# A change to a kernel

A Trainium2 kernel in Tile for eight cores. Each change is traced through the code before it is run; then its result is given, and at the end why.

## The inputs

From the reference program:

~~~python
kernel_name = 'mk_rec_standalone_d1_rec_r8_3d0e9f'
_drawn_inputs = setup_float32
def setup_float32(seed: int=0):
    np.random.seed(seed)
    _w = jnp.asarray
    def _rec_inputs():
        import jax
        import jax.numpy as jnp
        _rk = jax.random.key(0)
        r_inputs = -0.000520686 + 1.00062 * jax.random.normal(jax.random.fold_in(_rk, 1), (512, 256), jnp.float32)
        return r_inputs
    r_inputs = _rec_inputs()
    def _L0_rec_setup():
        import jax, jax.numpy as jnp
        import numpy as np
        NUM_FIELDS = 32
        EMBED_DIM = 64
        CIN_UNITS = [128, 128, 128]
        BATCH = 1024
        key = jax.random.key(0)
        ks = jax.random.split(key, 9)
        inputs = jax.random.normal(ks[0], (BATCH, NUM_FIELDS * EMBED_DIM), dtype=jnp.float32)
        W1 = jax.random.normal(ks[1], (CIN_UNITS[0], NUM_FIELDS * NUM_FIELDS), dtype=jnp.float32) * 0.02
        b1 = jax.random.normal(ks[2], (CIN_UNITS[0],), dtype=jnp.float32) * 0.02
        W2 = jax.random.normal(ks[3], (CIN_UNITS[1], NUM_FIELDS * CIN_UNITS[0]), dtype=jnp.float32) * 0.02
        b2 = jax.random.normal(ks[4], (CIN_UNITS[1],), dtype=jnp.float32) * 0.02
        W3 = jax.random.normal(ks[5], (CIN_UNITS[2], NUM_FIELDS * CIN_UNITS[1]), dtype=jnp.float32) * 0.02
        b3 = jax.random.normal(ks[6], (CIN_UNITS[2],), dtype=jnp.float32) * 0.02
        fc_W = jax.random.normal(ks[7], (1, sum(CIN_UNITS)), dtype=jnp.float32) * 0.02
        fc_b = jax.random.normal(ks[8], (1,), dtype=jnp.float32) * 0.02
        return {'inputs': inputs, 'W1': W1, 'b1': b1, 'W2': W2, 'b2': b2, 'W3': W3, 'b3': b3, 'fc_W': fc_W, 'fc_b': fc_b}
    _L0_rec_all = _L0_rec_setup()
    _L0_rec_in = {k: v for k, v in _L0_rec_all.items() if k in ('W1', 'b1', 'W2', 'b2', 'W3', 'b3', 'fc_W', 'fc_b')}
    del _L0_rec_all
    return {'r_inputs': r_inputs, 'L0_rec_W1': _L0_rec_in['W1'], 'L0_rec_b1': _L0_rec_in['b1'], 'L0_rec_W2': _L0_rec_in['W2'], 'L0_rec_b2': _L0_rec_in['b2'], 'L0_rec_W3': _L0_rec_in['W3'], 'L0_rec_b3': _L0_rec_in['b3'], 'L0_rec_fc_W': _L0_rec_in['fc_W'], 'L0_rec_fc_b': _L0_rec_in['fc_b']}
def setup_float32(seed=0):
    import zlib
    import numpy as np
    out = dict(_drawn_inputs(seed))
    spreads = {}
    factors = {}
    for name, (base, spread) in spreads.items():
        noise = np.random.default_rng([zlib.crc32(name.encode()), seed]).standard_normal(out[name].shape)
        drawn = base * np.exp(spread * noise) if base else spread * noise
        out[name] = jnp.asarray(drawn.astype(out[name].dtype))
    for name, factor in factors.items():
        out[name] = (out[name] * factor).astype(out[name].dtype)
    return out
def setup_inputs():
    return {k: jnp.asarray(v).astype(jnp.bfloat16) for k, v in setup_float32(0).items()}
~~~

## The kernel

This version passes the check below.

~~~python
import struct
from concourse import mybir
BF = mybir.dt.bfloat16
F32 = mybir.dt.float32
ALU = mybir.AluOpType
ACTF = mybir.ActivationFunctionType
ENG = mybir.EngineType
GROUPS = [list(range(8))]
ONE_PAIR = struct.unpack("f", struct.pack("I", 0x3F803F80))[0]
def input_shard_spec():
    m = ("core_a", "core_b", "hbm")
    return {
        "r_inputs": (m, None),
        "L0_rec_W1": (None, m),
        "L0_rec_W2": (None, m),
        "L0_rec_W3": (None, m),
    }
def kernel(tc, ins, outs):
    nc = tc.nc
    x, w1, w2, w3 = (ins[k] for k in ("r_inputs", "L0_rec_W1", "L0_rec_W2", "L0_rec_W3"))
    fcw, fcb = ins["L0_rec_fc_W"], ins["L0_rec_fc_b"]
    b1, b2, b3 = ins["L0_rec_b1"], ins["L0_rec_b2"], ins["L0_rec_b3"]
    with (
        tc.sbuf_pool(name="sb", bufs=1) as sb,
        tc.psum_pool(name="psA", bufs=4) as psA,
        tc.psum_pool(name="ps", bufs=1) as ps,
        nc.allow_non_contiguous_dma(reason="small vectors"),
        tc.manual_schedule(engines={ENG.PE, ENG.DVE, ENG.Activation, ENG.SP, ENG.Pool}),
    ):
        w3s = sb.tile([128, 4, 128], BF, name="w3s")
        w2s = sb.tile([128, 4, 128], BF, name="w2s")
        w1s = sb.tile([128, 128], BF, name="w1s")
        B = sb.tile([128, 512], BF, name="B")
        ones = sb.tile([128, 128], BF, name="ones")
        idn_t = sb.tile([128, 128], BF, name="idn_t")
        E = sb.tile([128, 6, 4, 32], BF, name="E")
        ad = [sb.tile([128, 512], BF, name=f"a{t}") for t in (6, 7)]
        fcc = sb.tile([128, 3], BF, name="fcc")
        b1b = sb.tile([128, 128], BF, name="b1b")
        b2c = sb.tile([128, 1], BF, name="b2c")
        b3c = sb.tile([128, 1], BF, name="b3c")
        X0e = sb.tile([128, 512], BF, name="X0e")
        LB = sb.tile([128, 129], BF, name="LB")
        dm = sb.tile([128, 512], BF, name="dm")
        x1 = sb.tile([128, 4, 129], F32, name="x1")
        sel = sb.tile([128, 2], F32, name="sel")
        v3m = sb.tile([128, 4], BF, name="v3m")
        v3t = sb.tile([128, 8, 4], BF, name="v3t")
        w1m = sb.tile([128, 128], BF, name="w1m")
        w1t = sb.tile([128, 8, 128], BF, name="w1t")
        cm = sb.tile([128, 256], BF, name="cm")
        C = sb.tile([128, 8, 128], BF, name="C")
        fcbb = sb.tile([2, 1], BF, name="fcbb")
        fcbf = sb.tile([2, 1], F32, name="fcbf")
        ym = sb.tile([2, 4], BF, name="ym")
        ya = sb.tile([2, 8, 4], BF, name="ya")
        ysum = sb.tile([128, 4], F32, name="ysum")
        junk = sb.tile([128, 4, 129], BF, name="junk")
        idn = idn_t[:]
        xv = x.rearrange("(b h4) (hh d) -> (h4 hh) b d", b=8, hh=4)
        nc.gpsimd.dma_start(out=fcc[:], in_=fcw.rearrange("a (j p) -> p (a j)", p=128))
        nc.sync.dma_start(out=X0e[0:32, :].rearrange("p (b d) -> p b d", b=8), in_=xv)
        nc.sync.dma_start(out=w3s[:].rearrange("p a b -> p (a b)"), in_=w3[:, :])
        nc.sync.dma_start(out=w1s[:], in_=w1[:, :])
        nc.sync.dma_start(out=w2s[:].rearrange("p a b -> p (a b)"), in_=w2[:, :])
        nc.vector.memset(ones[:].bitcast(F32), ONE_PAIR)
        nc.gpsimd.affine_select(out=idn, in_=ones[:], pattern=[[-1, 128]], compare_op=ALU.is_equal,
                                fill=0.0, base=0, channel_multiplier=1)
        nc.gpsimd.dma_start(out=b2c[:], in_=b2.rearrange("(p a) -> p a", a=1))
        nc.gpsimd.dma_start(out=b3c[:], in_=b3.rearrange("(p a) -> p a", a=1))
        nc.vector.memset(dm[:], 0.0)
        nc.scalar.activation(junk[0:1, 0, 0:1], dm[0:1, 0:1], ACTF.Copy)
        nc.vector.memset(LB[:], 0.0)
        nc.sync.dma_start(out=b1b[:], in_=b1.rearrange("(a p) -> a p", a=1).to_broadcast([128, 128]))
        for t, a in ((6, ad[0]), (7, ad[1])):
            nc.sync.dma_start(out=a[:], in_=X0e[4 * t:4 * t + 4, :].unsqueeze(1).to_broadcast([4, 32, 512]))
            if t == 6:
                nc.sync.dma_start(out=LB[32:33, 0:128], in_=fcw[0:1, 0:128])
                nc.sync.dma_start(out=fcbb[:], in_=fcb.rearrange("(p a) -> p a", a=1).to_broadcast([2, 1]))
        nc.vector.memset(x1[:, :, 128:129], 1.0)
        nc.vector.memset(sel[:], 0.0)
        nc.vector.memset(sel[0:64, 0:1], 1.0)
        nc.vector.memset(sel[64:128, 1:2], 1.0)
        nc.vector.memset(X0e[32:64, :].bitcast(F32), ONE_PAIR)
        nc.vector.memset(X0e[64:128, :].bitcast(F32), ONE_PAIR)
        nc.vector.tensor_copy(E[:, 0:4].rearrange("p t h g -> p (t h) g"),
                              idn[:, 0:16].unsqueeze(2).to_broadcast([128, 16, 32]))
        nc.scalar.activation(E[:, 4:6].rearrange("p t h g -> p (t h) g"),
                             idn[:, 16:24].unsqueeze(2).to_broadcast([128, 8, 32]), ACTF.Copy)
        x1ps = ps.tile([128, 4, 128], F32, name="x1ps")
        misc = ps.tile([128, 64], F32, name="misc")
        cps = ps.tile([128, 256], F32, name="cps")
        wps = ps.tile([128, 128], BF, name="w")
        def warm(n, cols=512):
            for _ in range(n):
                nc.tensor.matmul(x1ps[:].rearrange("p a b -> p (a b)")[:, 0:cols], dm[:, 0:128], dm[:, 0:cols],
                                 start=True, stop=True)
        with tc.collective(replica_groups=GROUPS, sems=5,
                           shared_outs=[v3t[:], w1t[:], C[:], LB[0:32, 0:128], ya[:]]) as cc:
            sv, sw, sc, sl, sy = cc.sems
            XX = [sb.tile([128, 512], BF, name=f"xx{t}") for t in range(8)]
            def rep(t):
                A = psA.tile([128, 512], F32, name="A")
                nc.tensor.matmul(A[:], E[:, t].rearrange("p a b -> p (a b)"), X0e[:], start=True, stop=True)
                return A
            def copy_a(t, A):
                a = sb.tile([128, 512], BF, name=f"a{t}")
                nc.scalar.activation(a[:], A[:], ACTF.Copy)
                return a
            def square(t, a, eng=None):
                (eng or nc.vector).tensor_mul(XX[t][:], a[:], B[:])
            warm(3)
            nc.tensor.matmul(x1ps[:].rearrange("p a b -> p (a b)"), dm[:, 0:128], dm[:], start=True, stop=False)
            A0 = rep(0)
            A1 = rep(1)
            nc.vector.tensor_copy(B[0:32, :], X0e[0:32, :])
            nc.scalar.activation(B[64:96, :], X0e[0:32, :], ACTF.Copy)
            nc.vector.tensor_copy(B[32:64, :], X0e[0:32, :])
            nc.vector.tensor_copy(B[96:128, :], X0e[0:32, :])
            for i in range(4):
                nc.tensor.matmul(misc[:, i:i + 1], w3s[:, i, :], fcc[:, 2:3], start=True, stop=True)
            nc.scalar.activation(v3m[:], misc[:, 0:4], ACTF.Copy)
            iv = cc.remote_dma_broadcast_einops(v3t[:], v3m[:], remote_sem=sv, repeat="R p f -> S p R f")
            cc.wait_inc(sv, iv, acquire=[v3t[:]])
            V3 = v3t[:].rearrange("p r f -> p (r f)")
            nc.tensor.transpose(wps[:], w1s[:], idn)
            nc.scalar.activation(w1m[:], wps[:], ACTF.Copy)
            iw = cc.remote_dma_broadcast_einops(w1t[:], w1m[:], remote_sem=sw, repeat="R p f -> S p R f")
            cc.wait_inc(sw, iw, acquire=[w1t[:]])
            square(0, A0)
            A2 = rep(2)
            A3 = rep(3)
            square(1, A1)
            a2 = copy_a(2, A2)
            a3 = copy_a(3, A3)
            square(2, a2)
            A4 = rep(4)
            for i in range(4):
                nc.tensor.matmul(cps[32 * i:32 * i + 32, 0:128], V3, w2s[:, i, :], start=True, stop=True,
                                 tile_position=(0, 32 * i))
            for i in range(4):
                nc.tensor.matmul(cps[32 * i:32 * i + 32, 128:256], fcc[:, 1:2].to_broadcast([128, 32]), w2s[:, i, :],
                                 start=True, stop=True, tile_position=(0, 32 * i))
            nc.tensor.matmul(misc[0:32, 8:9], V3, b2c[:], start=True, stop=True)
            nc.tensor.matmul(misc[32:33, 8:9], fcc[:, 1:2], b2c[:], start=True, stop=False)
            nc.tensor.matmul(misc[32:33, 8:9], fcc[:, 2:3], b3c[:], start=False, stop=True)
            nc.scalar.activation(cm[:], cps[:], ACTF.Copy)
            ic = cc.remote_dma_broadcast_einops(C[:], cm[:, 0:128], remote_sem=sc, repeat="R p f -> S p R f")
            cc.wait_inc(sc, ic, acquire=[C[:]])
            il = cc.remote_dma_broadcast_einops(LB[0:32, 0:128], cm[0:128:32, 128:256], remote_sem=sl,
                                                repeat="R h m -> S (R h) m")
            cc.wait_inc(sl, il, acquire=[LB[0:32, 0:128]])
            A5 = rep(5)
            nc.gpsimd.tensor_mul(XX[6][:], ad[0][:], B[:])
            square(4, A4)
            a5 = copy_a(5, A5)
            square(3, a3)
            square(5, a5)
            square(7, ad[1])
            nc.scalar.activation(LB[0:33, 128:129], misc[0:33, 8:9], ACTF.Copy)
            blk = [slice(128 * k, 128 * k + 128) for k in range(4)]
            for t in (0, 1, 2, 4, 3, 5, 7, 6):
                for k in range(4):
                    nc.tensor.matmul(x1ps[:, k], XX[t][:, blk[k]], w1t[:, t], start=False, stop=t == 6 and k == 3)
            nc.vector.tensor_add(x1[:, :, 0:128], x1ps[:], b1b[:].unsqueeze(1).to_broadcast([128, 4, 128]))
            dps = [psA.tile([128, 129], F32, name="A") for _ in range(4)]
            for k in range(4):
                nc.tensor.matmul(dps[k][:], X0e[:, blk[k]], LB[:, 0:129], start=True, stop=False)
                for t in range(8):
                    nc.tensor.matmul(dps[k][:, 0:128], XX[t][:, blk[k]], C[:, t], start=False, stop=t == 7)
                nc.vector.scalar_tensor_tensor(junk[:, k], dps[k][:], 1.0, x1[:, k], ALU.mult, ALU.mult,
                                               accum_out=ysum[:, k:k + 1])
            nc.vector.tensor_copy(fcbf[:], fcbb[:])
            nc.tensor.matmul(misc[0:2, 32:36], sel[:], ysum[:], start=True, stop=True)
            nc.vector.tensor_scalar(ym[:], misc[0:2, 32:36], fcbf[:], None, ALU.add)
            iy = cc.remote_dma_broadcast_einops(ya[:], ym[:], remote_sem=sy, repeat="R p f -> S p R f")
            cc.wait_inc(sy, iy, acquire=[ya[:]])
        nc.sync.dma_start(out=outs[0].rearrange("(r k i) a -> i (r k a)", r=8, k=4),
                          in_=ya[:].rearrange("p r k -> p (r k)"))
~~~

## The check

Each version is built for the chip and then run in the instruction-level simulator with its race detector on. The run must end, and the outputs must be finite and agree with the reference within bounds. A version can fail by a data race, a semaphore race, a deadlock, NaN or inf, wrong values, a read of memory that it has not written, or a refusal by the build. The simulator fills memory that was never written with NaN and refuses most reads of bytes that still belong to an earlier tile. Tile gives a tile its slot at its first write; tiles of one tag take their slots in the order in which the code first writes them, while other ready work may be reordered; a deadlock over slots is found when the kernel is built.

## Change 1, to the kernel above

~~~diff
--- before.py
+++ after.py
@@ -22,9 +22,10 @@
     b1, b2, b3 = ins["L0_rec_b1"], ins["L0_rec_b2"], ins["L0_rec_b3"]
     with (
         tc.sbuf_pool(name="sb", bufs=1) as sb,
-        tc.psum_pool(name="psA", bufs=4) as psA,
+        tc.psum_pool(name="psA", bufs=5) as psA,
         tc.psum_pool(name="ps", bufs=1) as ps,
         nc.allow_non_contiguous_dma(reason="small vectors"),
+        nc.allow_low_precision(reason="the last sum rounds to the output's type"),
         tc.manual_schedule(engines={ENG.PE, ENG.DVE, ENG.Activation, ENG.SP, ENG.Pool}),
     ):
         w3s = sb.tile([128, 4, 128], BF, name="w3s")
@@ -33,7 +34,12 @@
         B = sb.tile([128, 512], BF, name="B")
         ones = sb.tile([128, 128], BF, name="ones")
         idn_t = sb.tile([128, 128], BF, name="idn_t")
-        E = sb.tile([128, 6, 4, 32], BF, name="E")
+        E = sb.tile([128, 2, 4, 32], BF, name="E")
+        EW = sb.tile([128, 4, 32], BF, name="EW")
+        X0p = sb.tile([128, 512], BF, name="X0p")
+        yb = sb.tile([128, 4, 32], F32, name="yb")
+        yt0 = sb.tile([128, 65], F32, name="yt0")
+        yt1 = sb.tile([128, 2, 33], F32, name="yt1")
         ad = [sb.tile([128, 512], BF, name=f"a{t}") for t in (6, 7)]
         fcc = sb.tile([128, 3], BF, name="fcc")
         b1b = sb.tile([128, 128], BF, name="b1b")
@@ -43,18 +49,15 @@
         LB = sb.tile([128, 129], BF, name="LB")
         dm = sb.tile([128, 512], BF, name="dm")
         x1 = sb.tile([128, 4, 129], F32, name="x1")
-        sel = sb.tile([128, 2], F32, name="sel")
         v3m = sb.tile([128, 4], BF, name="v3m")
         v3t = sb.tile([128, 8, 4], BF, name="v3t")
         w1m = sb.tile([128, 128], BF, name="w1m")
         w1t = sb.tile([128, 8, 128], BF, name="w1t")
         cm = sb.tile([128, 256], BF, name="cm")
         C = sb.tile([128, 8, 128], BF, name="C")
-        fcbb = sb.tile([2, 1], BF, name="fcbb")
-        fcbf = sb.tile([2, 1], F32, name="fcbf")
-        ym = sb.tile([2, 4], BF, name="ym")
-        ya = sb.tile([2, 8, 4], BF, name="ya")
-        ysum = sb.tile([128, 4], F32, name="ysum")
+        fcbb = sb.tile([128, 1], BF, name="fcbb")
+        ym = sb.tile([128, 2], BF, name="ym")
+        ya = sb.tile([4, 8, 2], BF, name="ya")
         junk = sb.tile([128, 4, 129], BF, name="junk")
         idn = idn_t[:]
         xv = x.rearrange("(b h4) (hh d) -> (h4 hh) b d", b=8, hh=4)
@@ -66,31 +69,30 @@
         nc.vector.memset(ones[:].bitcast(F32), ONE_PAIR)
         nc.gpsimd.affine_select(out=idn, in_=ones[:], pattern=[[-1, 128]], compare_op=ALU.is_equal,
                                 fill=0.0, base=0, channel_multiplier=1)
+        nc.gpsimd.memset(X0p[:].bitcast(F32), ONE_PAIR)
         nc.gpsimd.dma_start(out=b2c[:], in_=b2.rearrange("(p a) -> p a", a=1))
         nc.gpsimd.dma_start(out=b3c[:], in_=b3.rearrange("(p a) -> p a", a=1))
         nc.vector.memset(dm[:], 0.0)
         nc.scalar.activation(junk[0:1, 0, 0:1], dm[0:1, 0:1], ACTF.Copy)
         nc.vector.memset(LB[:], 0.0)
         nc.sync.dma_start(out=b1b[:], in_=b1.rearrange("(a p) -> a p", a=1).to_broadcast([128, 128]))
-        for t, a in ((6, ad[0]), (7, ad[1])):
-            nc.sync.dma_start(out=a[:], in_=X0e[4 * t:4 * t + 4, :].unsqueeze(1).to_broadcast([4, 32, 512]))
-            if t == 6:
-                nc.sync.dma_start(out=LB[32:33, 0:128], in_=fcw[0:1, 0:128])
-                nc.sync.dma_start(out=fcbb[:], in_=fcb.rearrange("(p a) -> p a", a=1).to_broadcast([2, 1]))
         nc.vector.memset(x1[:, :, 128:129], 1.0)
-        nc.vector.memset(sel[:], 0.0)
-        nc.vector.memset(sel[0:64, 0:1], 1.0)
-        nc.vector.memset(sel[64:128, 1:2], 1.0)
+        nc.vector.memset(yb[:], 0.0)
         nc.vector.memset(X0e[32:64, :].bitcast(F32), ONE_PAIR)
         nc.vector.memset(X0e[64:128, :].bitcast(F32), ONE_PAIR)
-        nc.vector.tensor_copy(E[:, 0:4].rearrange("p t h g -> p (t h) g"),
-                              idn[:, 0:16].unsqueeze(2).to_broadcast([128, 16, 32]))
-        nc.scalar.activation(E[:, 4:6].rearrange("p t h g -> p (t h) g"),
-                             idn[:, 16:24].unsqueeze(2).to_broadcast([128, 8, 32]), ACTF.Copy)
+        nc.vector.tensor_copy(E[:].rearrange("p t h g -> p (t h) g"),
+                              idn[:, 0:8].unsqueeze(2).to_broadcast([128, 8, 32]))
+        for t in range(2, 6):
+            r = 32 * (t % 4)
+            src = idn_t[r:r + 32, r + 4 * t:r + 4 * t + 4].unsqueeze(2).to_broadcast([32, 4, 32])
+            if t < 4:
+                nc.vector.tensor_copy(EW[r:r + 32], src)
+            else:
+                nc.scalar.activation(EW[r:r + 32], src, ACTF.Copy)
         x1ps = ps.tile([128, 4, 128], F32, name="x1ps")
         misc = ps.tile([128, 64], F32, name="misc")
-        cps = ps.tile([128, 256], F32, name="cps")
-        wps = ps.tile([128, 128], BF, name="w")
+        cw = ps.tile([128, 320], F32, name="cw")
+        cps, wps = cw[:, 0:256], cw[:, 256:320].bitcast(BF)
         def warm(n, cols=512):
             for _ in range(n):
                 nc.tensor.matmul(x1ps[:].rearrange("p a b -> p (a b)")[:, 0:cols], dm[:, 0:128], dm[:, 0:cols],
@@ -99,42 +101,56 @@
                            shared_outs=[v3t[:], w1t[:], C[:], LB[0:32, 0:128], ya[:]]) as cc:
             sv, sw, sc, sl, sy = cc.sems
             XX = [sb.tile([128, 512], BF, name=f"xx{t}") for t in range(8)]
+            x0n = X0e[:].rearrange("p (b u d) -> p u b d", b=8, u=2)
             def rep(t):
                 A = psA.tile([128, 512], F32, name="A")
-                nc.tensor.matmul(A[:], E[:, t].rearrange("p a b -> p (a b)"), X0e[:], start=True, stop=True)
+                nc.tensor.matmul(A[:], E[:, t].rearrange("p a b -> p (a b)"), x0n, start=True, stop=True)
                 return A
+            def rep32(t):
+                r = 32 * (t % 4)
+                A = psA.tile([128, 512], F32, name="A")
+                nc.tensor.matmul(A[:], EW[r:r + 32].rearrange("p a b -> p (a b)"), B[r:r + 32, :], start=True, stop=True)
+                return A
+            def permuted(out):
+                return out.rearrange("p (u b d) -> p u b d", b=8, u=2)
             def copy_a(t, A):
                 a = sb.tile([128, 512], BF, name=f"a{t}")
                 nc.scalar.activation(a[:], A[:], ACTF.Copy)
                 return a
             def square(t, a, eng=None):
                 (eng or nc.vector).tensor_mul(XX[t][:], a[:], B[:])
-            warm(3)
+            warm(2, 128)
+            warm(2)
             nc.tensor.matmul(x1ps[:].rearrange("p a b -> p (a b)"), dm[:, 0:128], dm[:], start=True, stop=False)
             A0 = rep(0)
             A1 = rep(1)
-            nc.vector.tensor_copy(B[0:32, :], X0e[0:32, :])
-            nc.scalar.activation(B[64:96, :], X0e[0:32, :], ACTF.Copy)
-            nc.vector.tensor_copy(B[32:64, :], X0e[0:32, :])
-            nc.vector.tensor_copy(B[96:128, :], X0e[0:32, :])
+            nc.vector.tensor_copy(permuted(B[0:32, :]), x0n[0:32])
+            nc.scalar.activation(permuted(B[64:96, :]), x0n[0:32], ACTF.Copy)
+            nc.vector.tensor_copy(permuted(B[32:64, :]), x0n[0:32])
+            nc.vector.tensor_copy(permuted(B[96:128, :]), x0n[0:32])
+            for t, a in ((6, ad[0]), (7, ad[1])):
+                nc.sync.dma_start(out=a[:], in_=B[4 * t:4 * t + 4, :].unsqueeze(1).to_broadcast([4, 32, 512]))
+                if t == 6:
+                    nc.sync.dma_start(out=LB[32:33, 0:128], in_=fcw[0:1, 0:128])
+                    nc.sync.dma_start(out=fcbb[:], in_=fcb.rearrange("(p a) -> p a", a=1).to_broadcast([128, 1]))
             for i in range(4):
                 nc.tensor.matmul(misc[:, i:i + 1], w3s[:, i, :], fcc[:, 2:3], start=True, stop=True)
             nc.scalar.activation(v3m[:], misc[:, 0:4], ACTF.Copy)
             iv = cc.remote_dma_broadcast_einops(v3t[:], v3m[:], remote_sem=sv, repeat="R p f -> S p R f")
             cc.wait_inc(sv, iv, acquire=[v3t[:]])
             V3 = v3t[:].rearrange("p r f -> p (r f)")
-            nc.tensor.transpose(wps[:], w1s[:], idn)
-            nc.scalar.activation(w1m[:], wps[:], ACTF.Copy)
+            nc.tensor.transpose(wps, w1s[:], idn)
+            nc.scalar.activation(w1m[:], wps, ACTF.Copy)
             iw = cc.remote_dma_broadcast_einops(w1t[:], w1m[:], remote_sem=sw, repeat="R p f -> S p R f")
             cc.wait_inc(sw, iw, acquire=[w1t[:]])
             square(0, A0)
-            A2 = rep(2)
-            A3 = rep(3)
+            A2, A3, A4, A5 = rep32(2), rep32(3), rep32(4), rep32(5)
             square(1, A1)
             a2 = copy_a(2, A2)
-            a3 = copy_a(3, A3)
+            square(3, A3)
             square(2, a2)
-            A4 = rep(4)
+            a4 = copy_a(4, A4)
+            nc.gpsimd.tensor_copy(X0p[0:32, :], B[0:32, :])
             for i in range(4):
                 nc.tensor.matmul(cps[32 * i:32 * i + 32, 0:128], V3, w2s[:, i, :], start=True, stop=True,
                                  tile_position=(0, 32 * i))
@@ -144,36 +160,46 @@
             nc.tensor.matmul(misc[0:32, 8:9], V3, b2c[:], start=True, stop=True)
             nc.tensor.matmul(misc[32:33, 8:9], fcc[:, 1:2], b2c[:], start=True, stop=False)
             nc.tensor.matmul(misc[32:33, 8:9], fcc[:, 2:3], b3c[:], start=False, stop=True)
-            nc.scalar.activation(cm[:], cps[:], ACTF.Copy)
+            nc.scalar.activation(cm[:], cps, ACTF.Copy)
             ic = cc.remote_dma_broadcast_einops(C[:], cm[:, 0:128], remote_sem=sc, repeat="R p f -> S p R f")
             cc.wait_inc(sc, ic, acquire=[C[:]])
             il = cc.remote_dma_broadcast_einops(LB[0:32, 0:128], cm[0:128:32, 128:256], remote_sem=sl,
                                                 repeat="R h m -> S (R h) m")
             cc.wait_inc(sl, il, acquire=[LB[0:32, 0:128]])
-            A5 = rep(5)
-            nc.gpsimd.tensor_mul(XX[6][:], ad[0][:], B[:])
-            square(4, A4)
             a5 = copy_a(5, A5)
-            square(3, a3)
+            square(6, ad[0])
+            square(4, a4)
             square(5, a5)
             square(7, ad[1])
             nc.scalar.activation(LB[0:33, 128:129], misc[0:33, 8:9], ACTF.Copy)
             blk = [slice(128 * k, 128 * k + 128) for k in range(4)]
-            for t in (0, 1, 2, 4, 3, 5, 7, 6):
+            for t in (0, 1, 3, 2, 6, 4, 5, 7):
                 for k in range(4):
-                    nc.tensor.matmul(x1ps[:, k], XX[t][:, blk[k]], w1t[:, t], start=False, stop=t == 6 and k == 3)
+                    nc.tensor.matmul(x1ps[:, k], XX[t][:, blk[k]], w1t[:, t], start=False, stop=t == 7 and k == 3)
             nc.vector.tensor_add(x1[:, :, 0:128], x1ps[:], b1b[:].unsqueeze(1).to_broadcast([128, 4, 128]))
             dps = [psA.tile([128, 129], F32, name="A") for _ in range(4)]
             for k in range(4):
-                nc.tensor.matmul(dps[k][:], X0e[:, blk[k]], LB[:, 0:129], start=True, stop=False)
+                nc.tensor.matmul(dps[k][:], X0p[:, blk[k]], LB[:, 0:129], start=True, stop=False)
                 for t in range(8):
                     nc.tensor.matmul(dps[k][:, 0:128], XX[t][:, blk[k]], C[:, t], start=False, stop=t == 7)
+                dh, bg = divmod(k, 2)
+                c = 2 * bg + dh
                 nc.vector.scalar_tensor_tensor(junk[:, k], dps[k][:], 1.0, x1[:, k], ALU.mult, ALU.mult,
-                                               accum_out=ysum[:, k:k + 1])
-            nc.vector.tensor_copy(fcbf[:], fcbb[:])
-            nc.tensor.matmul(misc[0:2, 32:36], sel[:], ysum[:], start=True, stop=True)
-            nc.vector.tensor_scalar(ym[:], misc[0:2, 32:36], fcbf[:], None, ALU.add)
-            iy = cc.remote_dma_broadcast_einops(ya[:], ym[:], remote_sem=sy, repeat="R p f -> S p R f")
+                                               accum_out=yb[:, c, 0:1])
+                if bg == 0:
+                    nc.vector.transpose(yt0[:, 32 * dh:32 * dh + 32], yb[:, c])
+                else:
+                    nc.vector.transpose(yt1[:, dh, 0:32], yb[:, c])
+                if k == 0:
+                    nc.vector.tensor_copy(yt0[:, 64:65], fcbb[:])
+                    nc.vector.tensor_copy(yt1[:, 0, 32:33], fcbb[:])
+                elif k == 1:
+                    nc.vector.reduce_sum(yt1[:, 1, 32:33], yt1[:, 0], axis=mybir.AxisListType.X)
+                elif k == 2:
+                    nc.vector.reduce_sum(ym[:, 0:1], yt0[:], axis=mybir.AxisListType.X)
+                else:
+                    nc.vector.reduce_sum(ym[:, 1:2], yt1[:, 1], axis=mybir.AxisListType.X)
+            iy = cc.remote_dma_broadcast_einops(ya[:], ym[0:128:32, :], remote_sem=sy, repeat="R p f -> S p R f")
             cc.wait_inc(sy, iy, acquire=[ya[:]])
-        nc.sync.dma_start(out=outs[0].rearrange("(r k i) a -> i (r k a)", r=8, k=4),
+        nc.sync.dma_start(out=outs[0].rearrange("(q g) a -> g (q a)", g=4),
                           in_=ya[:].rearrange("p r k -> p (r k)"))
~~~

### Trace

1. The hunks, in order:
   - psA goes from 4 to 5 buffers, and a low-precision permission is added.
   - E shrinks to two field tiles. EW, X0p, yb, yt0 and yt1 are new.
   - sel, fcbf and ysum go. fcbb becomes [128,1], ym [128,2] and ya [4,8,2].
   - Pool gains a memset of X0p. The ad, LB[32:33] and fcbb DMAs move into the collective, and ad now reads B.
   - EW is filled from diagonal blocks of idn. cps and wps become parts of one bank, cw.
   - rep reads the permuted view x0n. rep32 is new. B is written permuted.
   - The warm-up matmuls and the order of squares change. XX[6] moves from Pool to DVE.
   - dps uses X0p. The tail uses DVE transposes and reductions in place of the sel matmul, and the output view changes.

2. PSUM space. Five psA banks plus x1ps, misc and cw make 8, the limit that the Trainium skill's PSUM page gives. cw is 320·4 = 1280 bytes, one bank. SBUF growth is a few KiB at most.

3. psA slots. First writes run A0, A1, A2, A3, A4, A5, then four dps.
   - A0..A4 take slots 0..4. A5 can take slot 0 after `square(0, A0)`, which is written before the rep32 line and needs only A0 and B. Neither waits for A5.
   - The four dps tiles take slots that earlier A tiles have released; the last readers of those tiles (`square(0)`, `square(1)`, `copy_a(2)`, `square(3)`, `copy_a(4)`, `copy_a(5)`) are all written before the dps matmuls.
   - ACT's `cm` copy waits for PE's cps matmuls. Those sit behind rep32(5), which for its slot needs only DVE's square(0); the EW and B rows that it reads are written earlier in the code. No cycle.

4. Does EW select the right field?
   - t=2: r=64, idn rows 64..95, columns 72..75, so local rows 8..11.
   - t=3: r=96, columns 108..111, local 12..15.
   - t=4: r=0, columns 16..19.
   - t=5: r=32, columns 52..55, local 20..23.
   - Each quadrant of B holds the 32 fields, so output partition 32h+g is field 4t+h. The four r values cover EW once, and each is written before its read. Operands start at the same partition, one of 0/32/64/96. The four outputs lie in four different banks, so row tiles never share one.

5. Is the moving operand legal in rep? x0n is [128, 2, 8, 32] with steps 32, 64, 1: a partition dim and three free dims, 512 elements, into a flat 512-column bank. Streaming order is u, b, d, so A's column is 256u+32b+d. The counts agree; whether the builder objects to unequal dims is not shown. B is written through `permuted(...)` with the same [32,2,8,32] shape, hence the same column order, and rep32 and ad copy B's order.

6. X0p. Pool memsets all 128 rows, then copies `B[0:32, :]` into rows 0..31. That is a Pool write after a Pool write on one tile, with tracked dependencies, and B[0:32] is written by DVE earlier. dps therefore reads fields in rows 0..31, ones in row 32 for the fc weights, and ones against zero LB rows from 33 on. X0e rows 32..127 are still set to ones before rep reads them.

7. cw shared by transpose and cps. The transpose writes 128 bf16 at bytes 1024..1279: unit step, even count, word aligned. The Trainium skill's PSUM page says such a transpose clears the bank's bits; no group is open in cw then. ACT reads wps into w1m while later PE matmuls write columns 0..255 of the same bank. Could that collide? Both views belong to the tensor cw, and same-bank accesses by two engines within a tensor are serialized, so the matmul waits for the copy. Every cps matmul has start=True and stop=True, so a second start clearing the bits costs no partial sum.

8. Moved DMAs. ad[0] reads B rows 24..27 and ad[1] rows 28..31, after B[0:32] in code. On SP they hold back only LB[32:33] and fcbb, and B depends on no DMA after X0e. LB[32:33] lies outside the shared `LB[0:32, 0:128]`. It overwrites memset zeros and is read by dps, both tracked. The peers' target was cleared before the collective opens, as its place in the code requires.

9. x1ps. warm(2,128) and warm(2) are closed groups; the full zero matmul with start=True then covers all 512 columns. The order (0,1,3,2,6,4,5,7) names each t once and ends at 7, where stop is set. XX writers are squares 0,1,3,2,6,4,5,7, all present. squares 0, 1 and 3 take one PSUM input each.

10. Tail. Block k has dh=k//2 and bg=k%2; partition 32q+d is batch 4bg+q.
    - k=0: c=0. The accumulator writes yb[:,0,0], and the transpose moves each quadrant's column into row 32q of yt0[:,0:32]; the other rows take memset zeros. The bias goes to yt0[:,64] and yt1[:,0,32].
    - k=1: c=2. yt1[:,0,0:32] is filled; its 33 elements reduce into yt1[:,1,32].
    - k=2: c=1. yt0[:,32:64] is filled; all 65 elements reduce to ym[:,0].
    - k=3: c=3. yt1[:,1,0:32] is filled; 33 elements, including the dh=0 sum and bias, reduce to ym[:,1].
    - Every element is written before its reduction, and the bias counts once per batch. The transpose is 32 by 32 per quadrant with fp32 on both sides; the Trainium skill describes the blocks but states no bar on 4-byte elements.

11. bf16 output of reduce_sum would be the builder check at risk; `nc.allow_low_precision(...)` now covers it. yt1's reduction is fp32. DVE chains through yb, yt and ym carry tracked dependencies, which the DVE page says program order alone would not satisfy.

12. Output. `ym[0:128:32, :]` is 4 rows by 2, into ya[4,8,2]. Batch r·8+4·bg+g matches "(q g) a -> g (q a)" with q=2r+bg. sy keeps its single broadcast and wait; the other four semaphores are unchanged.

13. Weighing. No certain fault stands. The riskiest new accesses are cw's shared bank, closed by tensor-level bank serialization and by complete groups, and the strided rhs with flat output, whose counts agree. A builder refusal of the latter or of row-tiled operands is the residual doubt. The forecast is a pass.

Verdict before the run: it passes the check (chance of passing: 77 in 100).

### Result

The version passed the check.

## Why change 1 passed

A near version read memory that it had not written, or went out of bounds:

~~~text
concourse.bass_interp.WorkerFailure: Worker process crashed during simulation: 1 (exit code 1), 2 (exit code 1), 3 (exit code 1), 4 (exit code 1), 5 (exit code 1), 6 (exit code 1), 7 (exit code 1), 8 (exit code 1)
Worker 1 raised RuntimeError: Attempt to read data for sbuf tensor B_108 (id: 9) accessed memory that's uninitialized
(The other workers' errors are in this exception's `raised`, and on stderr.)
~~~

From that version to this one:

~~~diff
--- before.py
+++ after.py
@@ -77,9 +77,4 @@
         nc.vector.memset(LB[:], 0.0)
         nc.sync.dma_start(out=b1b[:], in_=b1.rearrange("(a p) -> a p", a=1).to_broadcast([128, 128]))
-        for t, a in ((6, ad[0]), (7, ad[1])):
-            nc.sync.dma_start(out=a[:], in_=B[4 * t:4 * t + 4, :].unsqueeze(1).to_broadcast([4, 32, 512]))
-            if t == 6:
-                nc.sync.dma_start(out=LB[32:33, 0:128], in_=fcw[0:1, 0:128])
-                nc.sync.dma_start(out=fcbb[:], in_=fcb.rearrange("(p a) -> p a", a=1).to_broadcast([128, 1]))
         nc.vector.memset(x1[:, :, 128:129], 1.0)
         nc.vector.memset(yb[:], 0.0)
@@ -134,4 +129,9 @@
             nc.vector.tensor_copy(permuted(B[32:64, :]), x0n[0:32])
             nc.vector.tensor_copy(permuted(B[96:128, :]), x0n[0:32])
+            for t, a in ((6, ad[0]), (7, ad[1])):
+                nc.sync.dma_start(out=a[:], in_=B[4 * t:4 * t + 4, :].unsqueeze(1).to_broadcast([4, 32, 512]))
+                if t == 6:
+                    nc.sync.dma_start(out=LB[32:33, 0:128], in_=fcw[0:1, 0:128])
+                    nc.sync.dma_start(out=fcbb[:], in_=fcb.rearrange("(p a) -> p a", a=1).to_broadcast([128, 1]))
             for i in range(4):
                 nc.tensor.matmul(misc[:, i:i + 1], w3s[:, i, :], fcc[:, 2:3], start=True, stop=True)
~~~

The change makes the last two field tiles come from `B` instead of `X0e`: `in_=B[4 * t:4 * t + 4, :]` reads rows 24 to 27 and 28 to 31. Dependencies follow the order in which the code is written, so a read is ordered only behind writers traced before it. Here the loop `for t, a in ((6, ad[0]), (7, ad[1])):` stands below `nc.vector.tensor_copy(permuted(B[0:32, :]), x0n[0:32])`, which fills all 512 columns of those rows: the permuted view covers u, b and d once each. Each DMA therefore waits for that copy.

The near version keeps the same loop where the old one stood, before the collective opens and before any line writes `B`. With no earlier writer there is nothing to wait for, and the simulator stopped with an uninitialized read of `sbuf tensor B_108`. The differing lines are only this loop's two positions, so the message ties to it.

The deciding rule comes from the message and the code: the bytes must have a writer earlier in the code. In the first kernel the loop could stand early because it read `X0e[4 * t:4 * t + 4, :]`, already loaded by the DMA from `xv`. The other readers, `rep32`, `square` and the `X0p` copy, also follow the writes of `B`.

The trace in hindsight. Step 8 decided it: it set the moved DMAs "after B[0:32] in code" and named rows 24 to 27 and 28 to 31, which recount correctly as 4·6 and 4·7. Step 4's selections also recount: 72, 108, 16 and 52 as first columns, minus r, give local 8, 12, 16 and 20. Step 10's sums of 65, 33 and 33 elements match the shapes. The pass settles the open doubts of steps 5, 10 and 13 for the build and simulator: the strided moving operand, the fp32 32 by 32 transposes and the row-tiled operands were accepted. Step 5 rightly said that the builder's rule on unequal dims was not shown; this pass shows only that this case was accepted. What a chip does is not run.

To carry over. When a DMA's source is switched to a tile computed later, check that the DMA's line stands below the lines that write every byte it reads; a position that was right for the old source may precede the new one's first write.
